# A change to a kernel

A Trainium2 kernel in Tile for eight cores. Each change is traced through the code before it is run; then its result is given, and at the end why.

## The inputs

From the reference program:

~~~python
kernel_name = 'mk_prb_d1_jaxref_r4_27c7b6'
~~~

The reference program's inputs, by name, type and shape, before any split over the cores:

~~~text
L0_attn_x: bfloat16 [4, 1024, 256]
L0_attn_W: bfloat16 [512, 256]
L0_ffn_Wq: bfloat16 [256, 256]
L0_ffn_Wk_c: bfloat16 [256, 64]
L0_ffn_Wv_c: bfloat16 [256, 64]
L0_ffn_Wk: bfloat16 [64, 256]
L0_ffn_Wv: bfloat16 [64, 256]
L0_ffn_Wo: bfloat16 [256, 256]
L0_ffn_W_shared_in: bfloat16 [256, 1024]
L0_ffn_W_shared_out: bfloat16 [512, 256]
L0_ffn_W1_shared: bfloat16 [256, 1024]
L0_ffn_W2_experts: bfloat16 [8, 512, 256]
L0_ffn_Wg_gate: bfloat16 [256, 2]
L0_ffn_We_gate: bfloat16 [256, 8]
L0_ffn_group_bias: bfloat16 [2]
L0_ffn_expert_bias: bfloat16 [8]
L0_ffn_norm1_w: bfloat16 [256]
L0_ffn_norm2_w: bfloat16 [256]
~~~

## The kernel

This version passes the check below. Parts that the changes do not touch are left out, as marked.

~~~python
import numpy as np
import concourse.bass as bass
import concourse.tile as tile
from concourse import mybir
BF = mybir.dt.bfloat16
HF = mybir.dt.float16
F32 = mybir.dt.float32
ALU = mybir.AluOpType
ACTF = mybir.ActivationFunctionType
AX = mybir.AxisListType
SHIFT2 = 30.0
def input_shard_spec():
    return {"L0_attn_x": (("core_a", "core_b"), None, None)}
def _tables():
    inv = 1.0 / 10000.0 ** (np.arange(0, 16, 2, dtype=np.float64) / 16)
    pos = np.arange(1024, dtype=np.float64)
    ang = pos[:, None] * inv[None, :]
    sin, cos = np.sin(ang), np.cos(ang)
    c16 = np.repeat(cos, 2, axis=1).T
    sgn = np.where(np.arange(16) % 2 == 0, -1.0, 1.0)[:, None]
    s16 = np.repeat(sin, 2, axis=1).T * sgn
    tk, tq = [], []
    for h in range(2):
        own = np.concatenate([np.arange(128) + 128 * (2 * i + h) for i in range(4)])
        oth = np.concatenate([np.arange(128) + 128 * (2 * i + 1 - h) for i in range(4)])
        order = np.concatenate([own, oth])
        t = np.concatenate([c16[:, order], s16[:, order]], 0)
        tk.append(np.tile(t, (4, 1)))
        cq = np.tile(c16[:, own], (8, 1)) * 0.25
        sq = np.tile(s16[:, own], (8, 1)) * 0.25
        tq.append(np.stack([cq, sq], 1))
    tk = np.stack(tk).astype(np.float16)
    tq = np.stack(tq).astype(np.float16)
    k = np.arange(128)
    tri = (k[:, None] <= k[None, :]).astype(np.float16)
    msk = np.stack([np.stack([tri, np.full((128, 128), float(h))], 1) for h in range(2)]).astype(np.float16)
    return tk, tq, msk
def kernel(tc, ins, outs):
    nc = tc.nc
    out = outs[0]
    I = {k.replace("L0_", ""): v for k, v in ins.items()}
    tk_np, tq_np, msk_np = _tables()
    d_tk = nc.inline_tensor(tk_np, name="tabk")
    d_tq = nc.inline_tensor(tq_np, name="tabq")
# ... lines 45 to 50 left out
    with ExitStack() as es:
        cst = es.enter_context(tc.sbuf_pool(name="cst", bufs=1))
        work = es.enter_context(tc.sbuf_pool(name="work", bufs=4))
# ... lines 54 to 56 left out
        def at(off, shape, dt, nm):
            uid[0] += 1
            return ps.tile(shape, dt, offset=off, name=f"{nm}_{uid[0]}")
        def bank(b, shape, dt, nm):
            return at(2048 * b, shape, dt, nm)
        scr = cst.tile([128, 2], F32, name="scr")
# ... lines 63 to 68 left out
        x_all = cst.tile([128, 8, 256], BF, name="x_all")
        nc.sync.dma_start(out=x_all[:, 0:4, :], in_=x[bass.ds(h, 1)].squeeze(0))
        nc.sync.dma_start(out=x_all[:, 4:8, :], in_=x[bass.ds(ho, 1)].squeeze(0))
        kp = lambda a: a.rearrange("(k p) c -> p k c", p=128)
        idh = cst.tile([128, 128], HF, name="idh")
        nc.scalar.dma_start(out=idh[:], in_=d_idh[:, :])
        wkvc = cst.tile([128, 2, 128], BF, name="wkvc")
        nc.scalar.dma_start(out=wkvc[:, :, 0:64], in_=kp(I["ffn_Wk_c"][:, :]))
        nc.scalar.dma_start(out=wkvc[:, :, 64:128], in_=kp(I["ffn_Wv_c"][:, :]))
        wk_n = cst.tile([64, 256], BF, name="wk_n")
        nc.scalar.dma_start(out=wk_n[:], in_=I["ffn_Wk"][:, :])
        wq_n = cst.tile([128, 2, 256], BF, name="wq_n")
        nc.scalar.dma_start(out=wq_n[:], in_=kp(I["ffn_Wq"][:, :]))
        tk = cst.tile([128, 1024], HF, name="tk")
        nc.sync.dma_start(out=tk[:], in_=d_tk[bass.ds(h, 1), :, :].squeeze(0))
        tq = cst.tile([128, 2, 512], HF, name="tq")
        nc.sync.dma_start(out=tq[:], in_=d_tq[bass.ds(h, 1), :, :, :].squeeze(0))
        wv = cst.tile([128, 256], BF, name="wv")
        nc.vector.memset(wv[0:64, :], 0.0)
        nc.scalar.dma_start(out=wv[64:128, :], in_=I["ffn_Wv"][:, :])
        msk = cst.tile([128, 2, 128], HF, name="msk")
        nc.sync.dma_start(out=msk[:], in_=d_msk[bass.ds(h, 1), :, :, :].squeeze(0))
        w_at = cst.tile([128, 4, 256], BF, name="w_at")
        nc.sync.dma_start(out=w_at[:], in_=kp(I["attn_W"][:, :]))
        wo = cst.tile([128, 4, 256], BF, name="wo")
# ... lines 94 to 97 left out
        n1 = cst.tile([128, 256], BF, name="n1")
        nc.sync.dma_start(out=n1[:], in_=I["ffn_norm1_w"][:].partition_broadcast(128))
        n2 = cst.tile([128, 256], BF, name="n2")
        nc.sync.dma_start(out=n2[:], in_=I["ffn_norm2_w"][:].partition_broadcast(128))
        gw = cst.tile([128, 2, 10], BF, name="gw")
        nc.sync.dma_start(out=gw[:, :, 0:2], in_=kp(I["ffn_Wg_gate"][:, :]))
        nc.sync.dma_start(out=gw[:, :, 2:10], in_=kp(I["ffn_We_gate"][:, :]))
        gb = cst.tile([128, 10], BF, name="gb")
        nc.sync.dma_start(out=gb[:, 0:2], in_=I["ffn_group_bias"][:].partition_broadcast(128))
        nc.sync.dma_start(out=gb[:, 2:10], in_=I["ffn_expert_bias"][:].partition_broadcast(128))
        trl = cst.tile([128, 2, 16], F32, name="trl")
        nc.sync.dma_start(out=trl[:], in_=d_tl[:, :, :])
        win = cst.tile([128, 2, 2, 1024], BF, name="win")
        nc.sync.dma_start(out=win[:, :, 0, :], in_=kp(I["ffn_W_shared_in"][:, :]))
        nc.sync.dma_start(out=win[:, :, 1, :], in_=kp(I["ffn_W1_shared"][:, :]))
        wso = cst.tile([128, 4, 256], BF, name="wso")
        nc.sync.dma_start(out=wso[:], in_=kp(I["ffn_W_shared_out"][:, :]))
        w2 = cst.tile([128, 4, 8, 256], BF, name="w2")
        for e in range(8):
            nc.sync.dma_start(out=w2[:, :, e, :], in_=kp(I["ffn_W2_experts"][e]))
        V = cst.tile([128, 8, 16, 32], HF, name="V")
        nc.gpsimd.memset(V[:, :, :, 16:32].rearrange("p s h e -> p (s h) e"), 1.0)
        mh = cst.tile([128, 4], F32, name="mh")
        nc.gpsimd.memset(mh[:], -0.5)
        onesb = cst.tile([128, 1], BF, name="onesb")
        nc.vector.memset(onesb[:], 1.0)
        idb = cst.tile([128, 128], BF, name="idb")
        nc.vector.tensor_copy(idb[:], idh[:])
        wkab = cst.tile([128, 16, 2, 16], BF, name="wkab")
        nc.vector.memset(wkab[64:128], 0.0)
        wk_v = wk_n[:].rearrange("p (h e) -> p h e", e=16)
        wk_s = wk_n[:].rearrange("p (h e t) -> p h e t", e=8, t=2)
        nc.vector.tensor_copy(wkab[0:64, :, 0, :], wk_v)
        kd = wkab[0:64, :, 1, :].rearrange("p h (e t) -> p h e t", t=2)
        nc.vector.tensor_copy(kd[:, :, :, 0], wk_s[:, :, :, 1])
        nc.vector.tensor_copy(kd[:, :, :, 1], wk_s[:, :, :, 0])
        wqa = cst.tile([128, 32, 2, 16], BF, name="wqa")
        wqb = cst.tile([128, 32, 2, 16], BF, name="wqb")
        wq_v = wq_n[:].rearrange("p k (h e) -> p (k h) e", e=16)
        wq_s = wq_n[:].rearrange("p k (h e t) -> p (k h) e t", e=8, t=2)
        for dup in range(2):
            nc.gpsimd.tensor_copy(wqa[:, :, dup, :], wq_v)
            qd = wqb[:, :, dup, :].rearrange("p h (e t) -> p h e t", t=2)
            nc.gpsimd.tensor_copy(qd[:, :, :, 0], wq_s[:, :, :, 1])
            nc.gpsimd.tensor_copy(qd[:, :, :, 1], wq_s[:, :, :, 0])
        wqa_f = wqa[:].rearrange("p (k h) t e -> p k (h t e)", k=2)
        wqb_f = wqb[:].rearrange("p (k h) t e -> p k (h t e)", k=2)
        wkab_f = wkab[:].rearrange("p h t e -> p (h t e)")
        def rsqrt(o, i, eps, n):
            t = work.tile([128, n], F32, name=f"rt{n}")
            nc.gpsimd.tensor_scalar(t[:], i, eps, None, op0=ALU.add)
            nc.gpsimd.tensor_tensor(o, t[:], mh[:, 0:n], op=ALU.pow)
        xn = cst.tile([128, 8, 256], HF, name="xn")
        xnT = cst.tile([128, 2, 1024], HF, name="xnT")
        mv = cst.tile([128, 8, 2], F32, name="mv")
        sd = cst.tile([128, 8], F32, name="sd")
        rs = cst.tile([128, 8], F32, name="rs")
        kvcT = cst.tile([128, 1024], HF, name="kvcT")
        kT = [cst.tile([128, 1024], HF, name=f"kT{c}") for c in range(4)]
        qT = [cst.tile([128, 512], HF, name=f"qT{c}") for c in range(4)]
        li1 = cst.tile([128, 4], F32, name="li1")
        linv = cst.tile([128, 17, 4], F32, name="linv")
        n1s = cst.tile([128, 256], F32, name="n1s")
        n2s = cst.tile([128, 256], F32, name="n2s")
        base = cst.tile([128, 4, 256], F32, name="base")
        w1T = cst.tile([128, 2, 256], BF, name="w1T")
        GT = cst.tile([128, 2, 512], HF, name="GT")
        oT1 = cst.tile([128, 2, 512], BF, name="oT1")
        P1 = [cst.tile([128, 2, (4 - j) * 128], BF, name=f"P1_{j}") for j in range(4)]
        res = cst.tile([128, 4, 256], BF, name="res")
        ons = [cst.tile([128, 4, 32], HF, name=f"on{i}") for i in range(3)]
        for o in ons:
            nc.gpsimd.memset(o[:], 0.0)
        every = [cst.tile([128, 8, 256], BF, name=f"every{i}") for i in range(4)]
        cc = es.enter_context(tc.collective(replica_groups=[list(range(8))], shared_outs=[e[:] for e in every], sems=4))
        ov_out = out.rearrange("b (i h p) d -> i p b h d", h=2, p=128)
        PE, ACT, DVE, POOL = "pe", "act", "dve", "pool"
        nodes = {}
        H = {}
        def N(name, eng, dur, deps, fn, prio=50, bank=None, free=None):
            nodes[name] = dict(name=name, eng=eng, dur=dur, deps=list(deps), fn=fn, prio=prio, bank=bank, free=free, order=len(nodes))
        cw = lambda cols: 0.5 * cols + 20
        def f_xn(s):
            nc.vector.tensor_scalar(xn[:, s, :], x_all[:, s, :], mv[:, s, 0:1], rs[:, s:s + 1], op0=ALU.subtract, op1=ALU.mult)
        def f_tr(g, k, off):
            tp = H["tr", g, k] = at(off, [128, 4, 128], HF, "tp")
            for j in range(4):
                nc.tensor.transpose(tp[:, j, :], xn[:, 4 * g + j, k * 128:(k + 1) * 128], idh[:])
        def f_trc(g, k):
            dst = xnT[:, k, 512 * g:512 * g + 512]
            src = H["tr", g, k][:].rearrange("p a b -> p (a b)")
            if k == 0:
                nc.vector.tensor_copy(dst, src)
            else:
                nc.scalar.copy(dst, src)
        def f_kvc(g, off):
            p = H["kvc", g] = at(off, [128, 512], F32, "kvp")
            for k in range(2):
                nc.tensor.matmul(p[:], lhsT=wkvc[:, k, :], rhs=xnT[:, k, 512 * g:512 * g + 512], start=(k == 0), stop=(k == 1))
        def f_kvcc(g):
            nc.scalar.copy(kvcT[:, 512 * g:512 * g + 512], H["kvc", g][:])
        def f_kp(c, g, off):
            p = H["kp", c, g] = at(off, [128, 512], F32, "kp")
            nc.tensor.matmul(p[:], lhsT=wkab_f[:, c * 128:(c + 1) * 128], rhs=kvcT[:, 512 * g:512 * g + 512], start=True, stop=True)
        def f_km(c, g):
            nc.vector.tensor_mul(kT[c][:, 512 * g:512 * g + 512], H["kp", c, g][:], tk[:, 512 * g:512 * g + 512])
        def f_qp(c, i, off):
            wf = (wqa_f, wqb_f)[i]
            p = H["qp", c, i] = at(off, [128, 512], F32, "qp")
            for k in range(2):
                nc.tensor.matmul(p[:], lhsT=wf[:, k, c * 128:(c + 1) * 128], rhs=xnT[:, k, 0:512], start=(k == 0), stop=(k == 1))
        def f_qm(c, i):
            t = H["qm", c, i] = work.tile([128, 512], HF, name=f"qr{i}")
            nc.vector.tensor_mul(t[:], H["qp", c, i][:], tq[:, i, :])
        def f_qa(c):
            nc.vector.tensor_add(qT[c][:], H["qm", c, 0][:], H["qm", c, 1][:])
        def f_vp(s2, off):
            p = H["vp", s2] = at(off, [128, 2, 256], F32, "vp")
            for j in range(2):
                s = 2 * s2 + j
                nc.tensor.matmul(p[:, j, :], lhsT=kvcT[:, s * 128:(s + 1) * 128], rhs=wv[:], start=True, stop=True)
        def f_vc(s2):
            nc.vector.tensor_copy(V[:, 2 * s2:2 * s2 + 2, :, 0:16].rearrange("p s h e -> p (s h) e"),
                                  H["vp", s2][:].rearrange("p s (h e) -> p (s h) e", e=16))
        def f_g(m, off):
            p = H["g", m] = at(off, [128, 512], F32, "gp")
            for k in range(2):
                nc.tensor.matmul(p[:], lhsT=w_at[:, k, m * 128:(m + 1) * 128], rhs=xnT[:, k, 0:512], start=(k == 0), stop=(k == 1))
        def f_gc(m):
            nc.vector.tensor_copy(GT[:, m, :], H["g", m][:])
        def f_w(off):
            tp = H["w"] = at(off, [128, 2, 2, 128], BF, "wtp")
            for m in range(2):
                for e in range(2):
                    nc.tensor.transpose(tp[:, m, e, :], w_at[:, 2 + e, m * 128:(m + 1) * 128], idb[:])
        def f_wc():
            nc.vector.tensor_copy(w1T[:], H["w"][:].rearrange("p m a b -> p m (a b)"))
        def f_s1(j, off):
            W = (4 - j) * 128
            sc = H["s1", j] = at(off[0], [128, 2, 512], F32, "sc1")
            for o in range(2):
                s = j + 4 * o
                for k in range(2):
                    nc.tensor.matmul(sc[:, o, 0:W], lhsT=xnT[:, k, s * 128:(s + 1) * 128], rhs=GT[:, k, j * 128:512], start=(k == 0), stop=(k == 1))
        def f_e1(j):
            nc.scalar.activation(P1[j][:], H["s1", j][:, :, 0:(4 - j) * 128], ACTF.Exp)
        def f_mk(j):
            nc.gpsimd.tensor_mul(P1[j][:, :, 0:128], P1[j][:, :, 0:128], msk[:])
        def f_o(m, q, off):
            p = H["o", m, q] = at(off, [128, 256], F32, "op")
            jm = 2 * q + 2
            for j in range(jm):
                lo = max(j, 2 * q)
                for o in range(2):
                    nc.tensor.matmul(p[:, (lo - 2 * q) * 128:256], lhsT=xn[:, j + 4 * o, m * 128:(m + 1) * 128],
                                     rhs=P1[j][:, o, (lo - j) * 128:(2 * q + 2 - j) * 128],
                                     start=(j == 0 and o == 0), stop=(j == jm - 1 and o == 1))
        def f_oc(m, q):
            nc.vector.tensor_copy(oT1[:, m, 256 * q:256 * q + 256], H["o", m, q][:])
        def f_l(off):
            p = H["l"] = at(off, [128, 4], F32, "lp")
            for i in range(4):
                for j in range(i + 1):
                    for o in range(2):
                        nc.tensor.matmul(p[:, i:i + 1], lhsT=P1[j][:, o, (i - j) * 128:(i - j + 1) * 128], rhs=onesb[:],
                                         start=(j == 0 and o == 0), stop=(j == i and o == 1))
        def f_lc():
            nc.vector.reciprocal(linv[:, 16, :], H["l"][:])
        def f_f(i, off):
            p = H["f", i] = at(off, [128, 256], F32, "fp")
            for m in range(2):
                nc.tensor.matmul(p[:], lhsT=oT1[:, m, i * 128:(i + 1) * 128], rhs=w1T[:, m, :], start=(m == 0), stop=(m == 1))
        def f_fc(i):
            nc.vector.scalar_tensor_tensor(base[:, i, :], H["f", i][:], linv[:, 16, i:i + 1], xn[:, i, :], op0=ALU.mult, op1=ALU.add)
        def f_fx(i):
            nc.gpsimd.tensor_add(base[:, i, :], base[:, i, :], x_all[:, i, :])
        def f_s(n, off):
# ... lines 275 to 279 left out
            for u in range(4):
                s = kk * 4 + u
                for j in range(4):
                    nc.tensor.matmul(scs[j // 2][:, j % 2, u * 128:(u + 1) * 128],
                                     lhsT=kT[c][32 * j:32 * j + 32, s * 128:(s + 1) * 128],
                                     rhs=qT[c][32 * j:32 * j + 32, b * 128:(b + 1) * 128], start=True, stop=True,
                                     tile_position=(32 * j, 0))
        def f_e(n, jp):
            P = H["P", n, jp] = pp.tile([128, 2, 512], BF, name="P")
            nc.scalar.activation(P[:], H["s", n, jp][:], ACTF.Exp, bias=-SHIFT2)
        def f_pv(g, off):
            b, c = divmod(g, 4)
            pv = H["pv", g] = at(off, [128, 128], F32, "pv")
            for s in range(8):
                n, u = 2 * g + s // 4, s % 4
                for j in range(4):
                    nc.tensor.matmul(pv[32 * j:32 * j + 32, :], lhsT=V[:, s, 4 * c + j, :],
                                     rhs=H["P", n, j // 2][:, j % 2, u * 128:(u + 1) * 128], start=(s == 0), stop=(s == 7),
                                     tile_position=(0, 32 * j))
        def f_t1(g):
            t = H["t1", g] = work.tile([128, 4, 32], F32, name="ot")
            nc.vector.transpose(t[:].rearrange("p a e -> p (a e)"), H["pv", g][:])
        def f_t2(g):
            b, c = divmod(g, 4)
            t, on = H["t1", g], ons[g % 3]
            nc.vector.reciprocal(linv[:, g, :], t[:, :, 16])
            nc.vector.tensor_mul(on[:, :, 0:16], t[:, :, 0:16], linv[:, g, :].unsqueeze(2).to_broadcast([128, 4, 16]))
            if c == 0:
                H["onT", b] = work.tile([128, 4, 128], HF, name="onT")
            nc.vector.transpose(H["onT", b][:, c, :], on[:].rearrange("p a e -> p (a e)"))
        def f_sa(t, off):
            p = H["sa", t] = at(off, [128, 256], F32, "sa")
            for c in range(4):
                nc.tensor.matmul(p[:], lhsT=H["onT", t][:, c, :], rhs=wo[:, c, :], start=(c == 0), stop=(c == 3))
        def f_y(t):
            y = H["y", t] = work.tile([128, 256], F32, name="y")
            nc.vector.tensor_add(y[:], H["sa", t][:], xn[:, t, :])
        def f_ss(t, src):
            ss = H["ss", src, t] = work.tile([128, 1], F32, name=f"ss{src}")
            sq = work.tile([128, 256], F32, name="sq")
            a = H[src, t]
            nc.vector.scalar_tensor_tensor(sq[:], a[:], 1.0, a[:], op0=ALU.mult, op1=ALU.mult, accum_out=ss[:])
        def f_rm(t, src):
            rr = H["rr", src, t] = work.tile([128, 1], F32, name=f"rr{src}")
            rsqrt(rr[:], H["ss", src, t][:], 256e-6, 1)
        def f_x1(t):
            x1 = H["x1", t] = work.tile([128, 256], HF, name="x1")
            nc.vector.scalar_tensor_tensor(x1[:], H["y", t][:], H["rr", "y", t][:], n1s[:], op0=ALU.mult, op1=ALU.mult)
        def f_xt(t, off):
            tp = H["xt", t] = at(off, [128, 2, 128], HF, "tp3")
            for k in range(2):
                nc.tensor.transpose(tp[:, k, :], H["x1", t][:, k * 128:(k + 1) * 128], idh[:])
        def f_xc(t):
            x1T = H["x1T", t] = work.tile([128, 2, 128], HF, name="x1T")
            nc.vector.tensor_copy(x1T[:], H["xt", t][:])
        def f_ga(t, off):
            p = H["ga", t] = at(off, [128, 10], F32, "gp2")
            for k in range(2):
                nc.tensor.matmul(p[:], lhsT=H["x1T", t][:, k, :], rhs=gw[:, k, :], start=(k == 0), stop=(k == 1))
        g3 = lambda a: a.rearrange("p (g e) -> p g e", g=2)
        def f_gA(t):
            lg = H["lg", t] = work.tile([128, 10], F32, name="lg")
            nc.vector.tensor_add(lg[:], H["ga", t][:], gb[:])
            mg = work.tile([128, 2], F32, name="mg")
            nc.vector.tensor_reduce(mg[:], g3(lg[:, 2:10]), axis=AX.X, op=ALU.max)
            ev = H["ev", t] = work.tile([128, 10], F32, name="ev")
            nc.vector.tensor_sub(g3(ev[:, 0:8]), g3(lg[:, 2:10]), mg[:].unsqueeze(2).to_broadcast([128, 2, 4]))
        def f_gP(t):
            lg = H["lg", t]
            gd = H["gd", t] = work.tile([128, 2], F32, name="gd")
            nc.gpsimd.tensor_sub(gd[:, 0:1], lg[:, 0:1], lg[:, 1:2])
            nc.gpsimd.tensor_sub(gd[:, 1:2], lg[:, 1:2], lg[:, 0:1])
            gs = H["gs", t] = work.tile([128, 2], F32, name="gs")
            nc.gpsimd.tensor_scalar(gs[:, 0:1], gd[:, 0:1], 0.0, None, op0=ALU.is_ge)
            nc.gpsimd.tensor_scalar(gs[:, 1:2], gd[:, 1:2], 0.0, None, op0=ALU.is_gt)
        def f_gB(t):
            gd = H["gd", t]
            nc.vector.tensor_scalar(H["ev", t][:, 8:10], gd[:], gd[:, 0:1], gd[:, 1:2], op0=ALU.min, op1=ALU.min)
        def f_gX(t):
            ex = H["gex", t] = work.tile([128, 10], F32, name="ex")
            nc.scalar.activation(ex[:], H["ev", t][:], ACTF.Exp)
        def f_gC(t):
            evg = g3(H["ev", t][:, 0:8])
            a = evg.unsqueeze(3).to_broadcast([128, 2, 4, 4])
            b = evg.unsqueeze(2).to_broadcast([128, 2, 4, 4])
            c1 = work.tile([128, 2, 4, 4], F32, name="c1")
            c2 = work.tile([128, 2, 16], F32, name="c2")
            nc.vector.tensor_tensor(c1[:], b, a, op=ALU.is_gt)
            nc.vector.tensor_tensor(c2[:].rearrange("p g (a b) -> p g a b", a=4), b, a, op=ALU.is_equal)
            nc.vector.tensor_mul(c2[:], c2[:], trl[:])
            c1f = c1[:].rearrange("p g a b -> p g (a b)")
            nc.vector.tensor_add(c1f, c1f, c2[:])
            rk = H["rk", t] = work.tile([128, 8], F32, name="rk")
            nc.vector.tensor_reduce(g3(rk[:]), c1[:], axis=AX.X, op=ALU.add)
        def f_gD(t):
            ex = H["gex", t]
            es_ = work.tile([128, 2], F32, name="es_")
            nc.vector.tensor_reduce(es_[:], g3(ex[:, 0:8]), axis=AX.X, op=ALU.add)
            dn = work.tile([128, 2], F32, name="dn")
            nc.vector.scalar_tensor_tensor(dn[:], ex[:, 8:10], 1.0, es_[:], op0=ALU.add, op1=ALU.mult)
            nc.vector.reciprocal(dn[:], dn[:])
            gq = work.tile([128, 2], F32, name="gq")
            nc.vector.scalar_tensor_tensor(gq[:], H["gs", t][:], 0.5, dn[:], op0=ALU.mult, op1=ALU.mult)
            we = H["we", t] = work.tile([128, 8], F32, name="we")
            nc.vector.scalar_tensor_tensor(we[:], H["rk", t][:], 1.5, ex[:, 0:8], op0=ALU.is_lt, op1=ALU.mult)
            nc.vector.tensor_mul(g3(we[:]), g3(we[:]), gq[:].unsqueeze(2).to_broadcast([128, 2, 4]))
        def f_in(t, m, ab, off):
            p = H["in", t, m, ab] = at(off, [128, 4, 128], F32, "hp")
            for i in range(4):
                for k in range(2):
                    nc.tensor.matmul(p[:, i, :], lhsT=win[:, k, m, ab * 512 + i * 128: ab * 512 + (i + 1) * 128], rhs=H["x1T", t][:, k, :],
                                     start=(k == 0), stop=(k == 1))
        def f_ta(t, m):
            th = H["th", t, m] = work.tile([128, 4, 128], F32, name="th")
            nc.scalar.activation(th[:], H["in", t, m, 0][:], ACTF.Tanh, scale=0.5)
        def f_ha(t, m):
            sl = H["sl", t, m] = work.tile([128, 4, 128], HF, name="sl")
            nc.vector.scalar_tensor_tensor(sl[:], H["th", t, m][:], 1.0, H["in", t, m, 0][:], op0=ALU.add, op1=ALU.mult)
        def f_hb(t, m):
            hT = H["hT", t, m] = work.tile([128, 4, 128], HF, name=f"hT{m}")
            nc.vector.tensor_mul(hT[:], H["sl", t, m][:], H["in", t, m, 1][:])
        def f_so(t, off):
            p = H["so", t] = at(off, [128, 256], F32, "so")
            for i in range(4):
                nc.tensor.matmul(p[:], lhsT=H["hT", t, 0][:, i, :], rhs=wso[:, i, :], start=(i == 0), stop=(i == 3))
        def f_soc(t):
            acc = H["acc", t] = work.tile([128, 256], F32, name="acc")
            nc.vector.scalar_tensor_tensor(acc[:], H["so", t][:], 0.5, H["x1", t][:], op0=ALU.mult, op1=ALU.add)
        def f_ex(t, e2, off):
            p = H["ex", t, e2] = at(off, [128, 2, 256], F32, "ep")
            for i in range(4):
                nc.tensor.matmul(p[:].rearrange("p a b -> p (a b)"), lhsT=H["hT", t, 1][:, i, :],
                                 rhs=w2[:, i, 2 * e2:2 * e2 + 2, :].rearrange("p a b -> p (a b)"), start=(i == 0), stop=(i == 3))
        def f_exc(t, e2):
            acc = H["acc", t]
            for e in range(2):
                ee = 2 * e2 + e
                nc.vector.scalar_tensor_tensor(acc[:], H["ex", t, e2][:, e, :], H["we", t][:, ee:ee + 1], acc[:], op0=ALU.mult, op1=ALU.add)
        def f_r1(t):
            acc = H["acc", t]
            nc.vector.scalar_tensor_tensor(acc[:], acc[:], H["rr", "acc", t][:], n2s[:], op0=ALU.mult, op1=ALU.mult)
            nc.vector.tensor_add(res[:, t, :], acc[:], base[:, t, :])
        def f_bc(t):
            inc = cc.remote_dma_broadcast_einops(every[t][:], res[:, t, :], remote_sem=cc.sems[t], repeat="R p f -> S p R f")
            cc.wait_inc(cc.sems[t], inc, acquire=[every[t][:]])
            for b in range(4):
                nc.sync.dma_start(out=ov_out[t, :, b], in_=every[t][:, 2 * b:2 * b + 2, :])
        from functools import partial as F
        for s in range(8):
            N(("xn", s), DVE, 256, [], F(f_xn, s), prio=5)
# ... lines 430 to 435 left out
        for c in range(4):
            for i in range(2):
                N(("qp", c, i), PE, cw(1024) if c else 860, [("trc", 0, 0), ("trc", 0, 1)], F(f_qp, c, i), prio=10 + c, bank="misc")
                N(("qm", c, i), DVE, 602, [("qp", c, i)], F(f_qm, c, i), prio=5 if c == 0 else 10, free=("qp", c, i))
            N(("qa", c), DVE, 331, [("qm", c, 0), ("qm", c, 1)], F(f_qa, c), prio=5 if c == 0 else 10)
            for g in range(2):
                N(("kp", c, g), PE, cw(512) if c else 430, [("kvcc", g)], F(f_kp, c, g), prio=9 + c if c else 4, bank="misc")
                N(("km", c, g), DVE, 602, [("kp", c, g)], F(f_km, c, g), prio=5 if c == 0 else 10, free=("kp", c, g))
        for s2 in range(4):
            N(("vp", s2), PE, cw(512), [("kvcc", s2 // 2)], F(f_vp, s2), prio=10, bank="misc")
            N(("vc", s2), DVE, 598, [("vp", s2)], F(f_vc, s2), prio=9, free=("vp", s2))
        for m in range(2):
# ... lines 448 to 451 left out
        for n in range(32):
            b, r = divmod(n, 8)
            c, kk = divmod(r, 2)
            N(("s", n), PE, 350, [("km", c, kk), ("qa", c)], F(f_s, n), prio=0, bank=2)
            for jp in range(2):
                N(("e", n, jp), ACT, 904, [("s", n)], F(f_e, n, jp), prio=2, free=("s", n, jp))
        for j in range(4):
            W = (4 - j) * 128
# ... lines 460 to 462 left out
        for g in range(16):
            N(("pv", g), PE, 640, [("e", 2 * g + i, jp) for i in range(2) for jp in range(2)] + [("vc", i) for i in range(4)], F(f_pv, g), prio=3, bank="misc")
            N(("t1", g), DVE, 200, [("pv", g)], F(f_t1, g), prio=1, free=("pv", g))
            N(("t2", g), DVE, 520, [("t1", g)], F(f_t2, g), prio=6)
        for q in range(2):
# ... lines 468 to 472 left out
        for t in range(4):
# ... lines 474 to 488 left out
            N(("gB", t), DVE, 191, [("gP", t)], F(f_gB, t), prio=8)
            N(("gX", t), ACT, 100, [("gB", t)], F(f_gX, t), prio=3)
            N(("gC", t), DVE, 650, [("gA", t)], F(f_gC, t), prio=9)
            N(("gD", t), DVE, 600, [("gX", t), ("gC", t)], F(f_gD, t), prio=8)
# ... lines 493 to 503 left out
            N(("s2", t), DVE, 335, [("exc", t, e2) for e2 in range(4)], F(f_ss, t, "acc"), prio=7)
            N(("r2", t), POOL, 720, [("s2", t)], F(f_rm, t, "acc"), prio=7)
            N(("r1", t), DVE, 740, [("r2", t), ("fx", t)], F(f_r1, t), prio=7)
            N(("bc", t), POOL, 600, [("r1", t)], F(f_bc, t), prio=6)
        ring = [("s", n) for n in range(32)]
        for j in range(4):
            ring.insert(ring.index(("s", 9 + 2 * j)), ("s1", j))
        def schedule(T0, verbose=False):
            HOP = 200.0
            T = dict(T0)
# ... lines 514 to 521 left out
            order = []
            tail = [False]
            def avail(k):
                early = tail[0] or k[0] in ("tr", "kvc", "vp") or (k[0] in ("qp", "kp") and k[1] == 0)
                return [(v, bb) for bb, v in misc.items() if bb not in own and (early or bb >= 6)]
            while left:
                best = {}
# ... lines 529 to 552 left out
                for e, lst in best.items():
                    t0 = min(x[0] for x in lst)
                    c = min((x for x in lst if x[0] <= t0 + 30), key=lambda x: (x[1], x[2]))
                    if e == PE:
                        ss_ = [x for x in lst if x[3][0] in ("s", "s1")]
                        if ss_ and c is not ss_[0]:
                            st = ss_[0][0]
# ... lines 560 to 566 left out
                nd = left.pop(k)
                e = nd["eng"]
                T[e] = end[k] = t + nd["dur"]
                off = None
                if nd["bank"] in (1, 2):
                    ps_ = [(pair_nxt + i) % 3 for i in range(nd["bank"])]
# ... lines 573 to 601 left out
                order.append((k, off))
            return order, end
        order, end = schedule({PE: 8000.0, ACT: 9300.0, DVE: 8000.0, POOL: 11000.0})
        with tc.manual_schedule(engines={mybir.EngineType.PE, mybir.EngineType.Activation, mybir.EngineType.DVE, mybir.EngineType.Pool}):
            for s in range(8):
                st = work.tile([128, 6], F32, name="st")
                nc.vector.bn_stats(st[:], x_all[:, s, :])
                nc.vector.bn_aggr(mv[:, s, :], st[:])
            nc.scalar.activation(sd[:], mv[:, :, 1], ACTF.Sqrt, bias=1e-5)
            nc.vector.reciprocal(rs[:], sd[:])
            nc.scalar.activation(scr[:, 1:2], scr[:, 1:2], ACTF.Exp)
            nc.gpsimd.tensor_scalar(n1s[:], n1[:], 16.0, None, op0=ALU.mult)
            nc.gpsimd.tensor_scalar(n2s[:], n2[:], 16.0, None, op0=ALU.mult)
            for k, off in order:
                fn = nodes[k]["fn"]
                fn() if off is None else fn(off)
~~~

## The check

Each version is built for the chip and then run in the instruction-level simulator with its race detector on. The run must end, and the outputs must be finite and agree with the reference within bounds. A version can fail by a data race, a semaphore race, a deadlock, NaN or inf, wrong values, a read of memory that it has not written, or a refusal by the build. The simulator fills memory that was never written with NaN and refuses most reads of bytes that still belong to an earlier tile. Tile gives a tile its slot at its first write; tiles of one tag take their slots in the order in which the code first writes them, while other ready work may be reordered; a deadlock over slots is found when the kernel is built.

## Change 1, to the kernel above

~~~diff
--- before.py
+++ after.py
@@ -26,9 +26,8 @@
         order = np.concatenate([own, oth])
         t = np.concatenate([c16[:, order], s16[:, order]], 0)
         tk.append(np.tile(t, (4, 1)))
-        cq = np.tile(c16[:, own], (8, 1)) * 0.25
-        sq = np.tile(s16[:, own], (8, 1)) * 0.25
-        tq.append(np.stack([cq, sq], 1))
+        cs = np.stack([c16[:, own], s16[:, own]], 0) * 0.25
+        tq.append(cs.reshape(2, 16, 4, 128).transpose(3, 2, 0, 1))
     tk = np.stack(tk).astype(np.float16)
     tq = np.stack(tq).astype(np.float16)
     k = np.arange(128)
@@ -77,15 +76,15 @@
         nc.scalar.dma_start(out=wkvc[:, :, 64:128], in_=kp(I["ffn_Wv_c"][:, :]))
         wk_n = cst.tile([64, 256], BF, name="wk_n")
         nc.scalar.dma_start(out=wk_n[:], in_=I["ffn_Wk"][:, :])
-        wq_n = cst.tile([128, 2, 256], BF, name="wq_n")
-        nc.scalar.dma_start(out=wq_n[:], in_=kp(I["ffn_Wq"][:, :]))
+        wq = cst.tile([128, 2, 256], BF, name="wq")
+        nc.scalar.dma_start(out=wq[:], in_=kp(I["ffn_Wq"][:, :]))
         tk = cst.tile([128, 1024], HF, name="tk")
         nc.sync.dma_start(out=tk[:], in_=d_tk[bass.ds(h, 1), :, :].squeeze(0))
-        tq = cst.tile([128, 2, 512], HF, name="tq")
-        nc.sync.dma_start(out=tq[:], in_=d_tq[bass.ds(h, 1), :, :, :].squeeze(0))
+        tq = cst.tile([128, 4, 2, 16], HF, name="tq")
+        nc.sync.dma_start(out=tq[:], in_=d_tq[bass.ds(h, 1), :, :, :, :].squeeze(0))
         wv = cst.tile([128, 256], BF, name="wv")
         nc.vector.memset(wv[0:64, :], 0.0)
-        nc.scalar.dma_start(out=wv[64:128, :], in_=I["ffn_Wv"][:, :])
+        nc.sync.dma_start(out=wv[64:128, :], in_=I["ffn_Wv"][:, :])
         msk = cst.tile([128, 2, 128], HF, name="msk")
         nc.sync.dma_start(out=msk[:], in_=d_msk[bass.ds(h, 1), :, :, :].squeeze(0))
         w_at = cst.tile([128, 4, 256], BF, name="w_at")
@@ -122,27 +121,19 @@
         onesb = cst.tile([128, 1], BF, name="onesb")
         nc.vector.memset(onesb[:], 1.0)
         idb = cst.tile([128, 128], BF, name="idb")
-        nc.vector.tensor_copy(idb[:], idh[:])
         wkab = cst.tile([128, 16, 2, 16], BF, name="wkab")
         nc.vector.memset(wkab[64:128], 0.0)
-        wk_v = wk_n[:].rearrange("p (h e) -> p h e", e=16)
-        wk_s = wk_n[:].rearrange("p (h e t) -> p h e t", e=8, t=2)
-        nc.vector.tensor_copy(wkab[0:64, :, 0, :], wk_v)
-        kd = wkab[0:64, :, 1, :].rearrange("p h (e t) -> p h e t", t=2)
-        nc.vector.tensor_copy(kd[:, :, :, 0], wk_s[:, :, :, 1])
-        nc.vector.tensor_copy(kd[:, :, :, 1], wk_s[:, :, :, 0])
-        wqa = cst.tile([128, 32, 2, 16], BF, name="wqa")
-        wqb = cst.tile([128, 32, 2, 16], BF, name="wqb")
-        wq_v = wq_n[:].rearrange("p k (h e) -> p (k h) e", e=16)
-        wq_s = wq_n[:].rearrange("p k (h e t) -> p (k h) e t", e=8, t=2)
-        for dup in range(2):
-            nc.gpsimd.tensor_copy(wqa[:, :, dup, :], wq_v)
-            qd = wqb[:, :, dup, :].rearrange("p h (e t) -> p h e t", t=2)
-            nc.gpsimd.tensor_copy(qd[:, :, :, 0], wq_s[:, :, :, 1])
-            nc.gpsimd.tensor_copy(qd[:, :, :, 1], wq_s[:, :, :, 0])
-        wqa_f = wqa[:].rearrange("p (k h) t e -> p k (h t e)", k=2)
-        wqb_f = wqb[:].rearrange("p (k h) t e -> p k (h t e)", k=2)
         wkab_f = wkab[:].rearrange("p h t e -> p (h t e)")
+        def prep():
+            wk_v = wk_n[:].rearrange("p (h e) -> p h e", e=16)
+            wk_s = wk_n[:].rearrange("p (h e t) -> p h e t", e=8, t=2)
+            nc.gpsimd.tensor_copy(wkab[0:64, :, 0, :], wk_v)
+            kd = wkab[0:64, :, 1, :].rearrange("p h (e t) -> p h e t", t=2)
+            nc.gpsimd.tensor_copy(kd[:, :, :, 0], wk_s[:, :, :, 1])
+            nc.gpsimd.tensor_copy(kd[:, :, :, 1], wk_s[:, :, :, 0])
+            nc.gpsimd.tensor_copy(idb[:], idh[:])
+            nc.gpsimd.tensor_scalar(n1s[:], n1[:], 16.0, None, op0=ALU.mult)
+            nc.gpsimd.tensor_scalar(n2s[:], n2[:], 16.0, None, op0=ALU.mult)
         def rsqrt(o, i, eps, n):
             t = work.tile([128, n], F32, name=f"rt{n}")
             nc.gpsimd.tensor_scalar(t[:], i, eps, None, op0=ALU.add)
@@ -152,9 +143,10 @@
         mv = cst.tile([128, 8, 2], F32, name="mv")
         sd = cst.tile([128, 8], F32, name="sd")
         rs = cst.tile([128, 8], F32, name="rs")
+        nb = cst.tile([128, 8], F32, name="nb")
         kvcT = cst.tile([128, 1024], HF, name="kvcT")
         kT = [cst.tile([128, 1024], HF, name=f"kT{c}") for c in range(4)]
-        qT = [cst.tile([128, 512], HF, name=f"qT{c}") for c in range(4)]
+        qT = [cst.tile([128, 4, 128], HF, name=f"qT{t}") for t in range(4)]
         li1 = cst.tile([128, 4], F32, name="li1")
         linv = cst.tile([128, 17, 4], F32, name="linv")
         n1s = cst.tile([128, 256], F32, name="n1s")
@@ -177,8 +169,13 @@
         def N(name, eng, dur, deps, fn, prio=50, bank=None, free=None):
             nodes[name] = dict(name=name, eng=eng, dur=dur, deps=list(deps), fn=fn, prio=prio, bank=bank, free=free, order=len(nodes))
         cw = lambda cols: 0.5 * cols + 20
+        def f_nb():
+            nc.vector.scalar_tensor_tensor(nb[:], mv[:, :, 0], -1.0, rs[:], op0=ALU.mult, op1=ALU.mult)
         def f_xn(s):
-            nc.vector.tensor_scalar(xn[:, s, :], x_all[:, s, :], mv[:, s, 0:1], rs[:, s:s + 1], op0=ALU.subtract, op1=ALU.mult)
+            if s in (5, 7):
+                nc.scalar.activation(xn[:, s, :], x_all[:, s, :], ACTF.Identity, bias=nb[:, s:s + 1], scale=rs[:, s:s + 1])
+            else:
+                nc.vector.tensor_scalar(xn[:, s, :], x_all[:, s, :], mv[:, s, 0:1], rs[:, s:s + 1], op0=ALU.subtract, op1=ALU.mult)
         def f_tr(g, k, off):
             tp = H["tr", g, k] = at(off, [128, 4, 128], HF, "tp")
             for j in range(4):
@@ -201,24 +198,40 @@
             nc.tensor.matmul(p[:], lhsT=wkab_f[:, c * 128:(c + 1) * 128], rhs=kvcT[:, 512 * g:512 * g + 512], start=True, stop=True)
         def f_km(c, g):
             nc.vector.tensor_mul(kT[c][:, 512 * g:512 * g + 512], H["kp", c, g][:], tk[:, 512 * g:512 * g + 512])
-        def f_qp(c, i, off):
-            wf = (wqa_f, wqb_f)[i]
-            p = H["qp", c, i] = at(off, [128, 512], F32, "qp")
+        def f_qp(t, off):
+            p = H["qp", t] = at(off, [128, 256], F32, "qp")
             for k in range(2):
-                nc.tensor.matmul(p[:], lhsT=wf[:, k, c * 128:(c + 1) * 128], rhs=xnT[:, k, 0:512], start=(k == 0), stop=(k == 1))
-        def f_qm(c, i):
-            t = H["qm", c, i] = work.tile([128, 512], HF, name=f"qr{i}")
-            nc.vector.tensor_mul(t[:], H["qp", c, i][:], tq[:, i, :])
-        def f_qa(c):
-            nc.vector.tensor_add(qT[c][:], H["qm", c, 0][:], H["qm", c, 1][:])
+                nc.tensor.matmul(p[:], lhsT=xnT[:, k, t * 128:(t + 1) * 128], rhs=wq[:, k, :], start=(k == 0), stop=(k == 1))
+        def f_qm(t):
+            p = H["qp", t]
+            bc = lambda i: tq[:, t, i, :].unsqueeze(1).to_broadcast([128, 16, 16])
+            qc = H["qc", t] = work.tile([128, 16, 16], HF, name="qc")
+            qs = H["qs", t] = work.tile([128, 16, 16], HF, name="qs")
+            nc.vector.tensor_mul(qc[:], p[:].rearrange("p (h e) -> p h e", e=16), bc(0))
+            v4 = lambda a: a.rearrange("p h (e t) -> p h e t", t=2)
+            nc.vector.tensor_mul(v4(qs[:]), p[:].rearrange("p (h e t) -> p h e t", e=8, t=2)[:, :, :, ::-1], v4(bc(1)))
+        def f_qa(t):
+            qr = H["qr", t] = work.tile([128, 16, 2, 16], HF, name="qr")
+            b2 = lambda a: a[:].unsqueeze(2).to_broadcast([128, 16, 2, 16])
+            nc.vector.tensor_add(qr[:], b2(H["qc", t]), b2(H["qs", t]))
+        def f_qx(t, off):
+            p = H["qx", t] = at(off, [128, 4, 128], HF, "qx")
+            for c in range(4):
+                nc.tensor.transpose(p[:, c, :], H["qr", t][:, 4 * c:4 * c + 4, :, :].rearrange("p h d e -> p (h d e)"), idh[:])
+        def f_qe(t):
+            nc.vector.tensor_copy(qT[t][:], H["qx", t][:])
         def f_vp(s2, off):
             p = H["vp", s2] = at(off, [128, 2, 256], F32, "vp")
             for j in range(2):
                 s = 2 * s2 + j
                 nc.tensor.matmul(p[:, j, :], lhsT=kvcT[:, s * 128:(s + 1) * 128], rhs=wv[:], start=True, stop=True)
         def f_vc(s2):
-            nc.vector.tensor_copy(V[:, 2 * s2:2 * s2 + 2, :, 0:16].rearrange("p s h e -> p (s h) e"),
-                                  H["vp", s2][:].rearrange("p s (h e) -> p (s h) e", e=16))
+            o = V[:, 2 * s2:2 * s2 + 2, :, 0:16].rearrange("p s h e -> p (s h) e")
+            i = H["vp", s2][:].rearrange("p s (h e) -> p (s h) e", e=16)
+            if s2 < 2:
+                nc.scalar.copy(o, i)
+            else:
+                nc.vector.tensor_copy(o, i)
         def f_g(m, off):
             p = H["g", m] = at(off, [128, 512], F32, "gp")
             for k in range(2):
@@ -282,7 +295,7 @@
                 for j in range(4):
                     nc.tensor.matmul(scs[j // 2][:, j % 2, u * 128:(u + 1) * 128],
                                      lhsT=kT[c][32 * j:32 * j + 32, s * 128:(s + 1) * 128],
-                                     rhs=qT[c][32 * j:32 * j + 32, b * 128:(b + 1) * 128], start=True, stop=True,
+                                     rhs=qT[b][32 * j:32 * j + 32, c, :], start=True, stop=True,
                                      tile_position=(32 * j, 0))
         def f_e(n, jp):
             P = H["P", n, jp] = pp.tile([128, 2, 512], BF, name="P")
@@ -362,15 +375,14 @@
             evg = g3(H["ev", t][:, 0:8])
             a = evg.unsqueeze(3).to_broadcast([128, 2, 4, 4])
             b = evg.unsqueeze(2).to_broadcast([128, 2, 4, 4])
-            c1 = work.tile([128, 2, 4, 4], F32, name="c1")
+            c1 = H["c1", t] = work.tile([128, 2, 4, 4], F32, name="c1")
             c2 = work.tile([128, 2, 16], F32, name="c2")
-            nc.vector.tensor_tensor(c1[:], b, a, op=ALU.is_gt)
-            nc.vector.tensor_tensor(c2[:].rearrange("p g (a b) -> p g a b", a=4), b, a, op=ALU.is_equal)
-            nc.vector.tensor_mul(c2[:], c2[:], trl[:])
+            eng = nc.vector if t == 3 else nc.gpsimd
+            eng.tensor_tensor(c1[:], b, a, op=ALU.is_gt)
+            eng.tensor_tensor(c2[:].rearrange("p g (a b) -> p g a b", a=4), b, a, op=ALU.is_equal)
+            eng.tensor_mul(c2[:], c2[:], trl[:])
             c1f = c1[:].rearrange("p g a b -> p g (a b)")
-            nc.vector.tensor_add(c1f, c1f, c2[:])
-            rk = H["rk", t] = work.tile([128, 8], F32, name="rk")
-            nc.vector.tensor_reduce(g3(rk[:]), c1[:], axis=AX.X, op=ALU.add)
+            eng.tensor_add(c1f, c1f, c2[:])
         def f_gD(t):
             ex = H["gex", t]
             es_ = work.tile([128, 2], F32, name="es_")
@@ -380,6 +392,8 @@
             nc.vector.reciprocal(dn[:], dn[:])
             gq = work.tile([128, 2], F32, name="gq")
             nc.vector.scalar_tensor_tensor(gq[:], H["gs", t][:], 0.5, dn[:], op0=ALU.mult, op1=ALU.mult)
+            rk = H["rk", t] = work.tile([128, 8], F32, name="rk")
+            nc.vector.tensor_reduce(g3(rk[:]), H["c1", t][:], axis=AX.X, op=ALU.add)
             we = H["we", t] = work.tile([128, 8], F32, name="we")
             nc.vector.scalar_tensor_tensor(we[:], H["rk", t][:], 1.5, ex[:, 0:8], op0=ALU.is_lt, op1=ALU.mult)
             nc.vector.tensor_mul(g3(we[:]), g3(we[:]), gq[:].unsqueeze(2).to_broadcast([128, 2, 4]))
@@ -417,6 +431,11 @@
                 nc.vector.scalar_tensor_tensor(acc[:], H["ex", t, e2][:, e, :], H["we", t][:, ee:ee + 1], acc[:], op0=ALU.mult, op1=ALU.add)
         def f_r1(t):
             acc = H["acc", t]
+            if t < 3:
+                nc.gpsimd.tensor_scalar(acc[:], acc[:], H["rr", "acc", t][:], None, op0=ALU.mult)
+                nc.gpsimd.tensor_mul(acc[:], acc[:], n2s[:])
+                nc.gpsimd.tensor_add(res[:, t, :], acc[:], base[:, t, :])
+                return
             nc.vector.scalar_tensor_tensor(acc[:], acc[:], H["rr", "acc", t][:], n2s[:], op0=ALU.mult, op1=ALU.mult)
             nc.vector.tensor_add(res[:, t, :], acc[:], base[:, t, :])
         def f_bc(t):
@@ -425,8 +444,9 @@
             for b in range(4):
                 nc.sync.dma_start(out=ov_out[t, :, b], in_=every[t][:, 2 * b:2 * b + 2, :])
         from functools import partial as F
+        N(("nb",), DVE, 75, [], f_nb, prio=4)
         for s in range(8):
-            N(("xn", s), DVE, 256, [], F(f_xn, s), prio=5)
+            N(("xn", s), ACT if s in (5, 7) else DVE, 440 if s in (5, 7) else 256, [("nb",)] if s in (5, 7) else [], F(f_xn, s), prio=5)
         for g in range(2):
             for k in range(2):
                 N(("tr", g, k), PE, 430, [("xn", 4 * g + j) for j in range(4)], F(f_tr, g, k), prio=2, bank="misc")
@@ -434,16 +454,19 @@
             N(("kvc", g), PE, 860, [("trc", g, 0), ("trc", g, 1)], F(f_kvc, g), prio=3, bank="misc")
             N(("kvcc", g), ACT, 478, [("kvc", g)], F(f_kvcc, g), prio=1, free=("kvc", g))
         for c in range(4):
-            for i in range(2):
-                N(("qp", c, i), PE, cw(1024) if c else 860, [("trc", 0, 0), ("trc", 0, 1)], F(f_qp, c, i), prio=10 + c, bank="misc")
-                N(("qm", c, i), DVE, 602, [("qp", c, i)], F(f_qm, c, i), prio=5 if c == 0 else 10, free=("qp", c, i))
-            N(("qa", c), DVE, 331, [("qm", c, 0), ("qm", c, 1)], F(f_qa, c), prio=5 if c == 0 else 10)
             for g in range(2):
                 N(("kp", c, g), PE, cw(512) if c else 430, [("kvcc", g)], F(f_kp, c, g), prio=9 + c if c else 4, bank="misc")
                 N(("km", c, g), DVE, 602, [("kp", c, g)], F(f_km, c, g), prio=5 if c == 0 else 10, free=("kp", c, g))
+        for t in range(4):
+            pq = 3 if t == 0 else 12 + t
+            N(("qp", t), PE, cw(512) if t else 430, [("trc", 0, 0), ("trc", 0, 1)], F(f_qp, t), prio=pq, bank="misc")
+            N(("qm", t), DVE, 700, [("qp", t)], F(f_qm, t), prio=5 if t == 0 else 12, free=("qp", t))
+            N(("qa", t), DVE, 400, [("qm", t)], F(f_qa, t), prio=5 if t == 0 else 12)
+            N(("qx", t), PE, cw(512) if t else 430, [("qa", t)], F(f_qx, t), prio=pq, bank="misc")
+            N(("qe", t), DVE, 331, [("qx", t)], F(f_qe, t), prio=5 if t == 0 else 12, free=("qx", t))
         for s2 in range(4):
             N(("vp", s2), PE, cw(512), [("kvcc", s2 // 2)], F(f_vp, s2), prio=10, bank="misc")
-            N(("vc", s2), DVE, 598, [("vp", s2)], F(f_vc, s2), prio=9, free=("vp", s2))
+            N(("vc", s2), ACT if s2 < 2 else DVE, 520 if s2 < 2 else 598, [("vp", s2)], F(f_vc, s2), prio=3 if s2 < 2 else 9, free=("vp", s2))
         for m in range(2):
             N(("g", m), PE, cw(1024), [("trc", 0, 0), ("trc", 0, 1)], F(f_g, m), prio=15, bank="misc")
             N(("gc", m), DVE, 598, [("g", m)], F(f_gc, m), prio=12, free=("g", m))
@@ -452,7 +475,7 @@
         for n in range(32):
             b, r = divmod(n, 8)
             c, kk = divmod(r, 2)
-            N(("s", n), PE, 350, [("km", c, kk), ("qa", c)], F(f_s, n), prio=0, bank=2)
+            N(("s", n), PE, 290, [("km", c, kk), ("qe", b)], F(f_s, n), prio=0, bank=2)
             for jp in range(2):
                 N(("e", n, jp), ACT, 904, [("s", n)], F(f_e, n, jp), prio=2, free=("s", n, jp))
         for j in range(4):
@@ -461,7 +484,7 @@
             N(("e1", j), ACT, 50 + 1.667 * W, [("s1", j)], F(f_e1, j), prio=2, free=("s1", j, 0))
             N(("mk", j), POOL, 625, [("e1", j)], F(f_mk, j), prio=10)
         for g in range(16):
-            N(("pv", g), PE, 640, [("e", 2 * g + i, jp) for i in range(2) for jp in range(2)] + [("vc", i) for i in range(4)], F(f_pv, g), prio=3, bank="misc")
+            N(("pv", g), PE, 540, [("e", 2 * g + i, jp) for i in range(2) for jp in range(2)] + [("vc", i) for i in range(4)], F(f_pv, g), prio=3, bank="misc")
             N(("t1", g), DVE, 200, [("pv", g)], F(f_t1, g), prio=1, free=("pv", g))
             N(("t2", g), DVE, 520, [("t1", g)], F(f_t2, g), prio=6)
         for q in range(2):
@@ -488,8 +511,8 @@
             N(("gP", t), POOL, 650, [("gA", t)], F(f_gP, t), prio=8)
             N(("gB", t), DVE, 191, [("gP", t)], F(f_gB, t), prio=8)
             N(("gX", t), ACT, 100, [("gB", t)], F(f_gX, t), prio=3)
-            N(("gC", t), DVE, 650, [("gA", t)], F(f_gC, t), prio=9)
-            N(("gD", t), DVE, 600, [("gX", t), ("gC", t)], F(f_gD, t), prio=8)
+            N(("gC", t), DVE if t == 3 else POOL, 500 if t == 3 else 750, [("gA", t)], F(f_gC, t), prio=9)
+            N(("gD", t), DVE, 700, [("gX", t), ("gC", t), ("gP", t)], F(f_gD, t), prio=8)
             for m in (1, 0):
                 N(("in", t, m, 0), PE, cw(1024), [("xc", t)], F(f_in, t, m, 0), prio=pr - 4, bank="misc")
                 N(("ta", t, m), ACT, 520, [("in", t, m, 0)], F(f_ta, t, m), prio=1)
@@ -503,7 +526,7 @@
                 N(("exc", t, e2), DVE, 800, [("ex", t, e2), ("soc", t), ("gD", t)], F(f_exc, t, e2), prio=7, free=("ex", t, e2))
             N(("s2", t), DVE, 335, [("exc", t, e2) for e2 in range(4)], F(f_ss, t, "acc"), prio=7)
             N(("r2", t), POOL, 720, [("s2", t)], F(f_rm, t, "acc"), prio=7)
-            N(("r1", t), DVE, 740, [("r2", t), ("fx", t)], F(f_r1, t), prio=7)
+            N(("r1", t), DVE if t == 3 else POOL, 740 if t == 3 else 2000, [("r2", t), ("fx", t)], F(f_r1, t), prio=7)
             N(("bc", t), POOL, 600, [("r1", t)], F(f_bc, t), prio=6)
         ring = [("s", n) for n in range(32)]
         for j in range(4):
@@ -521,8 +544,9 @@
             own = {}
             order = []
             tail = [False]
+            pe_mode = [0]
             def avail(k):
-                early = tail[0] or k[0] in ("tr", "kvc", "vp") or (k[0] in ("qp", "kp") and k[1] == 0)
+                early = tail[0] or k[0] in ("tr", "kvc", "vp") or (k[0] in ("qp", "qx", "kp") and k[1] == 0)
                 return [(v, bb) for bb, v in misc.items() if bb not in own and (early or bb >= 6)]
             while left:
                 best = {}
@@ -553,6 +577,10 @@
                 for e, lst in best.items():
                     t0 = min(x[0] for x in lst)
                     c = min((x for x in lst if x[0] <= t0 + 30), key=lambda x: (x[1], x[2]))
+                    if e == PE and pe_mode[0] == 1:
+                        pv_ = [x for x in lst if x[3][0] == "pv" and x[0] <= T[PE] + 100]
+                        if pv_ and c[3][0] != "s":
+                            c = min(pv_)
                     if e == PE:
                         ss_ = [x for x in lst if x[3][0] in ("s", "s1")]
                         if ss_ and c is not ss_[0]:
@@ -566,6 +594,10 @@
                 t, _, _, k = ch
                 nd = left.pop(k)
                 e = nd["eng"]
+                if e == PE:
+                    md = {"s": 1, "pv": 2}.get(k[0], 0)
+                    t += 108 if md != pe_mode[0] else 0
+                    pe_mode[0] = md
                 T[e] = end[k] = t + nd["dur"]
                 off = None
                 if nd["bank"] in (1, 2):
@@ -601,17 +633,29 @@
                     print(f"{t:9.0f} {e:5s} {nd['dur']:5.0f} {k}")
                 order.append((k, off))
             return order, end
-        order, end = schedule({PE: 8000.0, ACT: 9300.0, DVE: 8000.0, POOL: 11000.0})
+        order, end = schedule({PE: 7500.0, ACT: 8500.0, DVE: 7400.0, POOL: 9000.0})
         with tc.manual_schedule(engines={mybir.EngineType.PE, mybir.EngineType.Activation, mybir.EngineType.DVE, mybir.EngineType.Pool}):
-            for s in range(8):
+            aggr = []
+            for s in (0, 1, 2, 4, 5, 6):
                 st = work.tile([128, 6], F32, name="st")
                 nc.vector.bn_stats(st[:], x_all[:, s, :])
-                nc.vector.bn_aggr(mv[:, s, :], st[:])
+                aggr.append((s, st))
+                if len(aggr) > 1:
+                    p, st = aggr.pop(0)
+                    nc.vector.bn_aggr(mv[:, p, :], st[:])
+            nc.vector.bn_aggr(mv[:, 6, :], aggr[0][1][:])
+            junk = cst.tile([128, 256], HF, name="junk")
+            asum = cst.tile([128, 2, 2], F32, name="asum")
+            for i, s in enumerate((3, 7)):
+                nc.scalar.activation(junk[:], x_all[:, s, :], ACTF.Identity, accum_out=asum[:, i, 0:1])
+                nc.scalar.activation(mv[:, s, 0:1], asum[:, i, 0:1], ACTF.Identity, scale=1.0 / 256)
+                nc.scalar.activation(asum[:, i, 0:1], asum[:, i, 0:1], ACTF.Identity, scale=-1.0 / 256)
+                nc.scalar.activation(junk[:], x_all[:, s, :], ACTF.Square, bias=asum[:, i, 0:1], accum_out=asum[:, i, 1:2])
+                nc.scalar.activation(mv[:, s, 1:2], asum[:, i, 1:2], ACTF.Identity, scale=1.0 / 256)
             nc.scalar.activation(sd[:], mv[:, :, 1], ACTF.Sqrt, bias=1e-5)
             nc.vector.reciprocal(rs[:], sd[:])
             nc.scalar.activation(scr[:, 1:2], scr[:, 1:2], ACTF.Exp)
-            nc.gpsimd.tensor_scalar(n1s[:], n1[:], 16.0, None, op0=ALU.mult)
-            nc.gpsimd.tensor_scalar(n2s[:], n2[:], 16.0, None, op0=ALU.mult)
+            prep()
             for k, off in order:
                 fn = nodes[k]["fn"]
                 fn() if off is None else fn(off)
~~~

### Trace

1. The diff in order:
 - `_tables`: tq becomes [128,4,2,16] per h.
 - Loads: `wq_n` becomes `wq`; `tq` reshaped; the `wv` load moves to the sync queue.
 - wkab/idb/n1s/n2s writes move into `prep()` on gpsimd; wqa/wqb are removed.
 - `nb` is added; qT is indexed by token block.
 - `f_nb`, and `f_xn` on ACT for s=5,7.
 - qp/qm/qa rewritten, qx/qe new, tags qc, qs, qr; `f_vc` partly on ACT.
 - `f_s` rhs is `qT[b][..., c, :]`.
 - `f_gC` on gpsimd for t<3, with rk moved to `f_gD`; `f_r1` on gpsimd for t<3.
 - Node lists, durations, deps, `avail`, `pe_mode`, start times.
 - Statistics: six slices by bn_stats, slices 3 and 7 by ACT sums.

2. Table layout. `cs` is [2,16,512]; `reshape(2, 16, 4, 128)` gives (i,e,t,p); `transpose(3, 2, 0, 1)` gives (p,t,i,e) = [128,4,2,16]. Stacked over h it has five axes, and the load indexes five and squeezes one. Column 128·t+p of `own` is token p of local block t, which is x_all slot t. The 0.25 factor stays. Shapes and values agree.

3. Is rotated q the same? Formerly q·cos + swapped q·signed sin, with the swap in the weights. Now `f_qp` puts tokens on partitions: lhsT is xnT[:,k,128t..], rhs is wq[:,k,:], output [128,256] F32, 1 KiB, one bank. `f_qm` multiplies by tq[:,t,0,:] broadcast over 16 heads, and the `::-1` view of each pair by tq[:,t,1,:]. For e=0 it takes x[1]·(-sin); for e=1, x[0]·sin; for e=15, x[14]·sin. These equal the old products. The reversed view starts one element later and steps -1 over two elements, so it stays within the pair and the tile. The F32 read is at a multiple of four bytes. The Trainium skill's VectorE page counts steps of ±1 as ordinary, and each instruction has one PSUM tensor input. Whether the slicing layer accepts `::-1` is not printed; that remains a small doubt.

4. Duplication and transpose. `qr` is [128,16,2,16]; both inputs broadcast with a zero step in the new axis, three free dims, like the [2,4,4] views in `f_gC`. For c=0, heads 0..3 flatten to 128 columns: row 32·j+16·d+e after transpose. kT rows come from wkab (h,t,e), the same 32·j+16·t+e, with tk holding c16 then s16. c=3 uses heads 12..15. qx is fp16 [128,4,128], 1 KiB; each 128-element output run is even, aligned and contiguous, so paired half-word transpose writes fall where addressed. `qe` copies all of it to qT[t].

5. Consumer: `f_s` n=0 has b=0,c=0; n=8 has b=1,c=0; n=31 has b=3,c=3. It reads qT[b][32j..32j+32, c, :], 128 columns, and depends on ("qe", b) and ("km", c, kk). Row starts 32j match `tile_position`. Every read byte has a producer earlier in the order.

6. Statistics loop: s=0 appends only; s=1 pops 0; s=2 pops 1; s=4 pops 2; s=5 pops 4; s=6 pops 5; the trailing line takes 6. Tag st has four slots and six tiles; the fifth, s=5, needs st of 0, whose aggr was emitted at s=1. The sixth needs s=1's, emitted at s=2. No slot cycle. Slices 3 and 7 get mv on ACT, so all eight are filled before Sqrt.

7. ACT arithmetic: sum into asum[:,i,0:1]; mean = sum/256; then asum becomes -mean in place; Square(x - mean) summed into asum[:,i,1:2], divided by 256. That is the population variance. Could a never-written accumulator be read? The Trainium skill's ScalarE tables page says the fp32 results are summed along the free dim into the engine's accumulator; asum is only the destination. No low-precision accumulation arises, since asum is F32. Junk is rewritten on the same engine and never consumed. Reset of the accumulator between instructions is not stated, a residual doubt.

8. `f_nb` gives nb = -mean·rs; Identity(x·rs + nb) equals (x - mean)·rs. It runs after rs in program order, and ("nb",) precedes xn 5 and 7. Both scalars are [128,1] F32 pointers. Legal.

9. `prep()` closes over n1s, n2s, assigned before the call. wkab rows 0..63 come from gpsimd, rows 64..127 from the vector memset, disjoint. kp, transposes with idb, x1 and r1 are all emitted after `prep()`. All operands are SBUF. Removed wqa, wqb have no printed reader left.

10. gpsimd moves. `f_gC` reads ev[0:8], c2, trl, all SBUF; the concurrent gB writes ev[8:10], disjoint bytes. c1 is kept in H and read in `f_gD`, whose deps include gC; tags c1 and rk have four tiles for four slots. gs comes from gP, now an explicit dep. For `f_r1`, t=0..2: acc·rr, ·n2s, +base into res, the same product. Consecutive Pool instructions touch the same partitions, so no other core's rows are read, and Tile adds waits anyway. bc follows r1.

11. `f_vc` for s2<2 uses `nc.scalar.copy` from PSUM into strided fp16 SBUF; ACT may read PSUM. s2=0,1 write V slots 0..3, DVE 4..7; pv depends on all four vc.

12. Schedule, partly left out: bank assignment itself is not visible. qp is freed by qm, qx by qe, both through `free=`, and `avail` admits qx for t=0 early. The new pv choice picks only from the list of ready nodes; `t += 108` only delays. Could in-order engines cross? `order` is a single topological emission, so every dependence points backward. Rotating work tags such as ot need t2(g) before t1(g+4); four groups are roughly 14 µs of Exp work, far above 520 ns, though exact order is unseen.

13. Space: removed wqa, wqb 4096 bytes, tq 1792, qr0/qr1 8192; added qc, qs, qr 2048+2048+4096, junk 512, a few dozen. Usage falls.

14. Nothing certain was found. The riskiest new access is the `::-1` PSUM read in `f_qm`, held inside its tile by step 3; behind it are accumulator handling and unseen scheduling lines. The forecast is a pass, with a build refusal as the first alternative.

Verdict before the run: it passes the check (chance of passing: 77 in 100).

### Result

The version was refused by the build.

~~~text
AssertionError: tensor_tensor on nc.gpsimd: is_gt with in0 dt.float32, in1 dt.float32 and out dt.float32 has no Pool-engine datapath: with a floating-point out the Pool engine runs only pow, or add, subtract and mult on floating-point inputs (neuron-cc: NCC_IBIR766 "the Pool engine only supports pow/add/subtract/mult for float TensorTensor", or NCC_IXCG966 / NCC_IXCG083 when in0 is a 32- or 64-bit integer); use nc.vector.tensor_tensor
~~~

## Trying a fix

The message refuses a `tensor_tensor` on `nc.gpsimd` with `is_gt`, both inputs and the output float32. For a floating-point output the Pool engine's `tensor_tensor` takes only pow, or add, subtract and mult on floating-point inputs. The line is `eng.tensor_tensor(c1[:], b, a, op=ALU.is_gt)` in `f_gC`: `eng` is `nc.gpsimd` for t below 3, and `ev` and `c1` are F32. The change set it off by moving those tiles off `nc.vector`; step 10 checked memory and bytes, not the operation. The next line, `is_equal`, has the same slip. A repair must form both comparisons from operations Pool has. `f_gP` already runs subtract, and `tensor_scalar` with `is_gt` and `is_ge`, on Pool. So b - a is compared with 0.0, and equality is `is_ge` minus `is_gt`. Moving the comparisons back to `nc.vector` would undo the intended move.

~~~diff
--- before.py
+++ after.py
@@ -379,8 +379,15 @@
             c2 = work.tile([128, 2, 16], F32, name="c2")
             eng = nc.vector if t == 3 else nc.gpsimd
-            eng.tensor_tensor(c1[:], b, a, op=ALU.is_gt)
-            eng.tensor_tensor(c2[:].rearrange("p g (a b) -> p g a b", a=4), b, a, op=ALU.is_equal)
+            c1f = c1[:].rearrange("p g a b -> p g (a b)")
+            c2v = c2[:].rearrange("p g (a b) -> p g a b", a=4)
+            if t == 3:
+                eng.tensor_tensor(c1[:], b, a, op=ALU.is_gt)
+                eng.tensor_tensor(c2v, b, a, op=ALU.is_equal)
+            else:
+                eng.tensor_sub(c2v, b, a)
+                eng.tensor_scalar(c1f, c2[:], 0.0, None, op0=ALU.is_gt)
+                eng.tensor_scalar(c2[:], c2[:], 0.0, None, op0=ALU.is_ge)
+                eng.tensor_sub(c2[:], c2[:], c1f)
             eng.tensor_mul(c2[:], c2[:], trl[:])
-            c1f = c1[:].rearrange("p g a b -> p g (a b)")
             eng.tensor_add(c1f, c1f, c2[:])
         def f_gD(t):
~~~

No comparing `tensor_tensor` is left on Pool. For finite logits the sign of b - a gives the same greater and equal flags, so c1 and c2 hold the old values before `trl`. No tile, node or dependency is added. Calls emitted before the first `f_gC`, the `::-1` view among them, were accepted when built. Left are the pointer scalar of `f_r1` on Pool, slot order under the new schedule, and later checks hidden by this refusal. Chance of passing: 77 in 100.

The patched version passed the check.

The run confirms that the patched version builds and passes; it was not run on a chip. The patch cures the fault for the check, adds no ordering between engines and keeps all of `f_gC` on Pool for t below 3. It gives up brevity: six Pool instructions there in place of four. The `gC` node's 750 in the hand-made schedule was written for the four and was left as it was; the check passes with it.

## Why change 1 failed

The rule that decides the case is in the message. It judges the operation and the dtypes of a Pool `tensor_tensor` together, wherever its operands lie. Before the change, `eng` did not exist in `f_gC`: both compares were written on `nc.vector`, which the Trainium skill's architecture overview lists for compares. The `tensor_mul` and `tensor_add` that moved with them are within what Pool is allowed.

On a chip. The build refuses this version, so no program exists and nothing reaches a chip.

The trace in hindsight. Step 10 went wrong. It visited `f_gC` and found that it "reads ev[0:8], c2, trl, all SBUF", and went on to bytes, slots and partitions. It never asked whether Pool's `tensor_tensor` takes `is_gt` and `is_equal` with a float32 output.

The printed code offered a warning sign. Before the change, the two-tensor calls on Pool were add, sub, mul and `pow`, all in the allowed list. Its `is_ge` and `is_gt` appeared only in `f_gP`, as `tensor_scalar` against 0.0, a different instruction. The change gave Pool's `tensor_tensor` two operations that it had nowhere in the printed code.

Step 14 ranked the `::-1` PSUM read as the riskiest access; the patched version keeps it and passes.

To carry over. When a `tensor_tensor` moves from `nc.vector` to `nc.gpsimd`, check each op together with its input and output dtypes, as well as the memory space: with a floating-point output, the build accepts only pow, or add, subtract and mult on floating-point inputs.
